# A change to a kernel

A Trainium2 kernel in raw Bass. Each change is traced through the code before it is run; then its result is given, and at the end why.

## The inputs

From the reference program:

~~~python
kernel_name = 'mk_prb_d1_jaxref_r8_9901a1'
~~~

The reference program's inputs, by name, type and shape:

~~~text
L0_attn_x: float32 [2, 512, 256]
L0_attn_Wq: float32 [256, 256]
L0_attn_Wk: float32 [256, 64]
L0_attn_Wv: float32 [256, 64]
L0_attn_Wo: float32 [256, 256]
L0_ffn_SU_ug: float32 [256]
L0_ffn_SU_dp: float32 [1024]
L0_ffn_Wscale_ug: float32 [2048]
L0_ffn_Wscale_dp: float32 [256]
L0_ffn_W_up: float32 [1024, 256]
L0_ffn_W_gate: float32 [1024, 256]
L0_ffn_W_down: float32 [256, 1024]
~~~

## The kernel

This version passes the check below.

~~~python
from contextlib import ExitStack
import concourse.bass as bass
from concourse import mybir
ALU = mybir.AluOpType
ACT = mybir.ActivationFunctionType
AX = mybir.AxisListType
F32 = mybir.dt.float32
F32R = mybir.dt.float32r
BF16 = mybir.dt.bfloat16
P = 128
B, S, E = 2, 512, 256
TOK = B * S
NH, NKV = 16, 4
D = E // NH
R = NH // NKV
F = 1024
KE = E // P
KF = F // P
C = S // P
T = TOK // P
NG = B * NKV
EPS = 1e-5
SCALE = float(D) ** -0.5
MASKED = -1.0e30
Q_PART = (0, 0, 0, 1, 1, 2)
K_PART = (0, 1, 2, 0, 1, 0)
TERMS = len(Q_PART)
MAX_ROW = TERMS * D
STACK = MAX_ROW + 2
PV_ORDER = (0, 1, 3, 2)
TILES = [(b, what) for b in range(B) for what in ("kv", "q0", "q1", "f0", "f1")]
TILE_BANK = (4, 5, 6, 7, 1, 0, 1, 2, 3, 0)
STACKED = [i for i, (b, what) in enumerate(TILES) if what[0] != "f"]
TURN_BANK = ((0, 1), (2, 3))
V_BANK = (0, 1)
HAD_BANK = (2, 3, 6, 7)
OPENING = [("T", 0), ("H", 0), (0,), (1,), ("T", 1), (2,), ("V", 0), (3,), (4,), (5,), ("F", 0), (6,),
           ("F", 1), (7,), (8,), ("F", 2), (9,), ("V", 1), ("F", 3)]
AHEAD = sum(step[0] == "F" for step in OPENING)
S_UNITS = [(3, (0, 1)), (3, (2, 3)), (0, (0, 1, 2, 3)), (1, (0, 1, 2, 3)), (2, (0, 1)), (2, (2, 3))]
NS = len(S_UNITS)
MT_UNIT = 2
NT = 5
FFN = [(b, n) for b in range(B) for n in range(KF)]
EARLY = 2
H_RING = 3
SLOTS = (NG - EARLY) * NT
PAUSE = 3 * KF
GU_RING = 4
def ffn_bank(u):
    return 4 + 2 * (u % 2)
def t_bank(i):
    return 4 + 2 * (i % 2)
def split_after(slot):
    n, r = divmod(slot + (2 if slot < PAUSE - 2 else 1), 3)
    return n if r == 0 else None
LAST_SPLIT = max(split_after(slot) or 0 for slot in range(SLOTS))
POOL_SPLITS = 2
def block_kernel(nc, x, xT, wqkv, wgu, wd, wo, vec, cst, yT, parts_dram):
    with ExitStack() as ctx:
        def sb(name, shape, dt, c=ctx):
            return c.enter_context(nc.sbuf_tensor(name, shape, dt))
        def sem(name):
            return ctx.enter_context(nc.semaphore(name))
        q_stack = sb("q_stack", [P, B * NH, S], BF16)
        k_stack = sb("k_stack", [P, NG, S], BF16)
        v_ones = sb("v_ones", [P, B, C, NKV, 32], F32)
        cst_sb = sb("cst_sb", [P, 3, P], F32)
        ident = cst_sb[:, 0, :]
        ident_bf = sb("ident_bf", [P, P], BF16)
        mask_bf = sb("mask_bf", [P, P], BF16)
        had = sb("had", [P, KE, E], F32R)
        vec_sb = sb("vec_sb", [P, 28], F32)
        su_ug = vec_sb[:, 0:2]
        s_gate_raw, s_up_raw = vec_sb[:, 2:10], vec_sb[:, 10:18]
        su_dp, s_dp_raw = vec_sb[:, 18:26], vec_sb[:, 26:28]
        s_gate = sb("s_gate", [P, KF], F32)
        s_up = sb("s_up", [P, KF], F32)
        s_dp = sb("s_dp", [P, KE], F32)
        half = sb("half", [P, 2], F32)
        table_warm = sb("table_warm", [P, 1], F32)
        stats = sb("stats", [P, T, 6], F32)
        mv = sb("mv", [P, T, 2], F32)
        var_eps = sb("var_eps", [P, T], F32)
        rstd = sb("rstd", [P, T], F32)
        rowmax = sb("rowmax", [P, NG, C, R], F32)
        negmax = sb("negmax", [P, NG, C, 2, R], BF16)
        negmaxT = sb("negmaxT", [2 * R, 2, S], BF16)
        recip = sb("recip", [P, C, R], F32)
        wd_b = sb("wd_b", [P, KF, E], F32)
        h_sb = [sb("h_b0", [P, KF, S], F32), None]
        with ExitStack() as c:
            xh = sb("xh", [P, KE, TOK // 2], F32R, c)
            xl = sb("xl", [P, KE, TOK // 2], F32R, c)
            xh1 = sb("xh1", [P, KE, TOK // 2], F32R, c)
            xl1 = sb("xl1", [P, KE, TOK // 2], F32R, c)
        xh, xl = [xh, xh1], [xl, xl1]
        h_sb[1] = sb("h_b1", [P, KF, S], F32)
        with ExitStack() as c:
            wd_a = sb("wd_a", [P, KF, E], F32, c)
        w2_h = sb("w2_h", [P, KF, E], F32R)
        with ExitStack() as c:
            x_sb = sb("x_sb", [P, T, E], F32, c)
        w2_l = sb("w2_l", [P, KF, E], F32R)
        with ExitStack() as c:
            part = sb("part", [P, len(STACKED), 3, S], BF16, c)
            rest = sb("rest", [P, 2, S], F32, c)
            vT = sb("vT", [P, B, S], F32, c)
            wqkv_sb = sb("wqkv_sb", [P, KE, 3 * P], F32, c)
            wqkv_h = sb("wqkv_h", [P, KE, 3 * P], F32R, c)
            wqkv_l = sb("wqkv_l", [P, KE, 3 * P], F32R, c)
            wgu_sb = sb("wgu_sb", [P, GU_RING, KE, 2 * P], F32, c)
            wgu_h = sb("wgu_h", [P, KE, 2 * F], F32R, c)
            wgu_l = sb("wgu_l", [P, KE, 2 * F], F32R, c)
            fh = sb("fh", [P, KE, TOK], F32R, c)
            fl = sb("fl", [P, KE, TOK], F32R, c)
            silu = sb("silu", [P, 2, S], F32, c)
            up = sb("up", [P, 2, S], F32, c)
        probs = sb("probs", [P, 2, NT, 2 * S], F32)
        acc = sb("acc", [P, KE, TOK], F32)
        o_sb = sb("o_sb", [P, T, E], F32)
        with ExitStack() as c:
            oT_sb = sb("oT_sb", [P, 2, S], F32, c)
        out_sb = sb("out_sb", [P, 2, S], F32)
        h_hi = sb("h_hi", [P, H_RING, S], F32R)
        h_lo = sb("h_lo", [P, H_RING, S], F32R)
        oh = sb("oh", [P, KE, TOK], F32R)
        ol = sb("ol", [P, KE, TOK], F32R)
        wo_sb = sb("wo_sb", [P, KE, E], F32)
        wo_h = sb("wo_h", [P, KE, E], F32R)
        wo_l = sb("wo_l", [P, KE, E], F32R)
        bank = ctx.enter_context(nc.psum_tensor("bank", [P, 8, S], F32))
        ld_x = [sem(f"ld_x{i}") for i in range(4)]
        ld_cst, ld_vec, ld_wqkv, ld_wd = sem("ld_cst"), sem("ld_vec"), sem("ld_wqkv"), sem("ld_wd")
        ld_wgu = [sem(f"ld_wgu{i}") for i in range(GU_RING)]
        ld_wo, ld_xT = sem("ld_wo"), sem("ld_xT")
        st_parts = [sem(f"st_parts{j}") for j in range(len(STACKED))]
        ld_stack = [sem(f"ld_stack{j}") for j in range(len(STACKED))]
        st_max = [sem(f"st_max{g}") for g in range(NG)]
        st_y = [sem(f"st_y{i}") for i in range(B * KE)]
        consts_cast = sem("consts_cast")
        scales_ready = sem("scales_ready")
        had_ready = sem("had_ready")
        filled = sem("filled")
        stat_done = sem("stat_done")
        rstd_done = sem("rstd_done")
        norm_done = sem("norm_done")
        xT_done = sem("xT_done")
        xh_done, xl_done = sem("xh_done"), sem("xl_done")
        wqkv_hi, wqkv_lo = sem("wqkv_hi"), sem("wqkv_lo")
        wgu_hi, wgu_lo = sem("wgu_hi"), sem("wgu_lo")
        tile_done = sem("tile_done")
        tile_first = sem("tile_first")
        tile_rest = sem("tile_rest")
        part_m, part_l = sem("part_m"), sem("part_l")
        vT_done = sem("vT_done")
        v_turned = sem("v_turned")
        v_ready = sem("v_ready")
        s_done = sem("s_done")
        max_done = sem("max_done")
        negmax_done = sem("negmax_done")
        negmaxT_done = sem("negmaxT_done")
        gate_done, up_done = sem("gate_done"), sem("up_done")
        silu_done, h_done = sem("silu_done"), sem("h_done")
        up_out = sem("up_out")
        stage_done = sem("stage_done")
        had_made, had_out = sem("had_made"), sem("had_out")
        w2_hi, w2_lo = sem("w2_hi"), sem("w2_lo")
        h_hi_done, h_lo_done = sem("h_hi_done"), sem("h_lo_done")
        h_used = sem("h_used")
        t_done = sem("t_done")
        exp_done = sem("exp_done")
        probs_masked = sem("probs_masked")
        pv_done = sem("pv_done")
        oT_out = sem("oT_out")
        o_turned = sem("o_turned")
        recip_done, o_done = sem("recip_done"), sem("o_done")
        acc_done = sem("acc_done")
        wo_hi, wo_lo = sem("wo_hi"), sem("wo_lo")
        ot_done = sem("ot_done")
        oh_done, ol_done = sem("oh_done"), sem("ol_done")
        attn_done = sem("attn_done")
        y_done = sem("y_done")
        block = ctx.enter_context(nc.Block())
        def toks(b):
            return slice(b * S, (b + 1) * S)
        @block.sync
        def _(sp):
            x_t = x.rearrange("(t p) e -> p t e", p=P)
            for i in range(2):
                sp.dma_start(x_sb[:, 2 * i:2 * i + 2, :], x_t[:, 2 * i:2 * i + 2, :]).then_inc(ld_x[i], 16)
            sp.dma_start(wd_b[:, :, :], wd.rearrange("(k p) n -> p k n", p=P)).then_inc(ld_wd, 16)
            sp.dma_start(wqkv_sb[:, :, :], wqkv.rearrange("(k p) n -> p k n", p=P)).then_inc(ld_wqkv, 16)
            for i in range(2, 4):
                sp.dma_start(x_sb[:, 2 * i:2 * i + 2, :], x_t[:, 2 * i:2 * i + 2, :]).then_inc(ld_x[i], 16)
            wgu_t = wgu.rearrange("(k p) n -> p k n", p=P)
            def load_gate_up(n):
                if n >= GU_RING:
                    sp.wait_ge(wgu_hi, n - GU_RING + 1)
                    sp.wait_ge(wgu_lo, n - GU_RING + 1)
                sp.dma_start(wgu_sb[:, n % GU_RING, :, :],
                             wgu_t[:, :, n * 2 * P:(n + 1) * 2 * P]).then_inc(ld_wgu[n % GU_RING], 16)
            for n in range(GU_RING):
                load_gate_up(n)
            def store_stack(j):
                b, what = TILES[STACKED[j]]
                sp.wait_ge(tile_first, STACKED[j] + 1)
                sp.wait_ge(part_m, j + 1)
                sp.wait_ge(part_l, j + 1)
                rows = slice(0, 64 if what == "kv" else P)
                sp.dma_start(parts_dram[j, rows], part[rows, j, :, :]).then_inc(st_parts[j], 16)
            def load_stack(j):
                b, what = TILES[STACKED[j]]
                sp.wait_ge(st_parts[j], 16)
                rows = slice(0, 64 if what == "kv" else P)
                src = parts_dram[j, rows].rearrange("(h d) a t -> a d h t", d=D)
                for blk in range(TERMS):
                    if what == "kv":
                        dst = k_stack[blk * D:(blk + 1) * D, b * NKV:(b + 1) * NKV, :]
                        a = K_PART[blk]
                    else:
                        h0 = b * NH + int(what[1]) * NH // 2
                        dst = q_stack[blk * D:(blk + 1) * D, h0:h0 + NH // 2, :]
                        a = Q_PART[blk]
                    sp.dma_start(dst, src[a]).then_inc(ld_stack[j], 16)
            store_stack(0)
            store_stack(1)
            load_gate_up(GU_RING)
            load_stack(0)
            store_stack(2)
            load_stack(1)
            load_gate_up(GU_RING + 1)
            load_stack(2)
            for n in range(GU_RING + 2, KF):
                load_gate_up(n)
            for j in range(3, 6):
                store_stack(j)
                if j > 3:
                    load_stack(j - 1)
            load_stack(5)
            for g in range(NG):
                sp.wait_ge(negmaxT_done, g + 1)
                for p in range(2):
                    sp.dma_start(q_stack[MAX_ROW + p:MAX_ROW + p + 1, g * R:(g + 1) * R, :],
                                 negmaxT[p * R:(p + 1) * R, g % 2, :]).then_inc(st_max[g], 16)
                if g == NG - EARLY - 1:
                    sp.wait_ge(h_done, len(FFN))
                    sp.dma_start(wo_sb[:, :, :], wo.rearrange("(k p) n -> p k n", p=P)).then_inc(ld_wo, 16)
                    sp.dma_start(acc[:, :, :], xT.rearrange("(k p) n -> p k n", p=P)).then_inc(ld_xT, 16)
            for i in range(B * KE):
                sp.wait_ge(y_done, i + 1)
                b, m = divmod(i, KE)
                sp.dma_start(yT[m * P:(m + 1) * P, toks(b)], out_sb[:, i % 2, :]).then_inc(st_y[i], 16)
            for i in range(B * KE):
                sp.wait_ge(st_y[i], 16)
        @block.gpsimd
        def _(pool):
            pool.memset(half[:, :], -0.5).then_inc(filled, 1)
            pool.wait_ge(filled, 1)
            pool.memset(v_ones[:, :, :, :, :], 1.0).then_inc(filled, 1)
            pool.wait_ge(filled, 2)
            for i in range(T // 2):
                pool.wait_ge(stat_done, 3 * (i + 1))
                pool.tensor_tensor(rstd[:, 2 * i:2 * i + 2], var_eps[:, 2 * i:2 * i + 2], half[:, :],
                                   ALU.pow).then_inc(rstd_done, 1)
                if i == 1:
                    pool.wait_ge(wqkv_hi, 1)
                    pool.wait_ge(ld_wqkv, 16)
                    pool.tensor_tensor(wqkv_l[:, :, :], wqkv_sb[:, :, :], wqkv_h[:, :, :].bitcast(F32),
                                       ALU.subtract).then_inc(wqkv_lo, 1)
            def gate_up_lo(n):
                pool.wait_ge(wgu_hi, n + 1)
                pool.wait_ge(ld_wgu[n % GU_RING], 16 * (n // GU_RING + 1))
                cols = slice(n * 2 * P, (n + 1) * 2 * P)
                pool.tensor_tensor(wgu_l[:, :, cols], wgu_sb[:, n % GU_RING, :, :],
                                   wgu_h[:, :, cols].bitcast(F32), ALU.subtract).then_inc(wgu_lo, 1)
            def hadamard_stage(s):
                src, dst = (wd_b, wd_a) if s % 2 else (wd_a, wd_b)
                if s:
                    pool.wait_ge(stage_done, 2 * s)
                else:
                    pool.wait_ge(had_out, 4)
                a = src[:, :, :].rearrange("p (u two w) n -> p two u (w n)", two=2, w=1 << s)
                o = dst[:, :, :].rearrange("p (u two w) n -> p two u (w n)", two=2, w=1 << s)
                pool.tensor_tensor(o[:, 0], a[:, 0], a[:, 1], ALU.add).then_inc(stage_done, 1)
                pool.tensor_tensor(o[:, 1], a[:, 0], a[:, 1], ALU.subtract).then_inc(stage_done, 1)
            for n in range(5):
                gate_up_lo(n)
            hadamard_stage(0)
            gate_up_lo(5)
            gate_up_lo(6)
            hadamard_stage(1)
            gate_up_lo(7)
            pool.wait_ge(wgu_lo, KF)
            pool.memset(k_stack[MAX_ROW:MAX_ROW + 2, :, :], 1.0).then_inc(filled, 1)
            pool.wait_ge(filled, 3)
            hadamard_stage(2)
            pool.wait_ge(w2_hi, 1)
            pool.tensor_tensor(w2_l[:, :, :], wd_b[:, :, :], w2_h[:, :, :].bitcast(F32),
                               ALU.subtract).then_inc(w2_lo, 1)
            for u in range(KF, len(FFN)):
                b, n = FFN[u]
                pool.wait_ge(h_done, KF)
                pool.wait_ge(silu_done, u + 1)
                pool.wait_ge(up_out, u - KF + 1)
                pool.tensor_tensor(h_sb[b][:, n, :], up[:, u % 2, :], silu[:, u % 2, :],
                                   ALU.mult).then_inc(h_done, 1)
            def split_h(i):
                pool.wait_ge(h_hi_done, i + 1)
                pool.tensor_tensor(h_lo[:, i, :], h_sb[0][:, i, :], h_hi[:, i, :].bitcast(F32),
                                   ALU.subtract).then_inc(h_lo_done, 1)
            for i in range(NG * NT):
                g, k = divmod(i, NT)
                pool.wait_ge(exp_done, i + 1)
                u = probs[:, g % 2, k, :]
                if k < 2:
                    v, pattern = u.rearrange("p (h q) -> p h q", h=2)[:, :, 0:P], [[0, 2], [1, P]]
                elif k < 4:
                    v = u.rearrange("p (h q) -> p h q", h=2)[:, :, 0:2 * P]
                    pattern = [[0, 2], [0, 2], [1, P]]
                else:
                    v, pattern = u.rearrange("p (h q) -> p h q", h=4)[:, :, 0:P], [[0, 4], [1, P]]
                pool.affine_select(out=v, in_=v, pattern=pattern, compare_op=ALU.is_ge, fill=0.0, base=0,
                                   channel_multiplier=-1).then_inc(probs_masked, 1)
                n = split_after(i - EARLY * NT)
                if n in range(POOL_SPLITS) and i >= EARLY * NT - 2:
                    split_h(n)
        @block.scalar
        def _(act):
            act.dma_start(cst_sb[:, :, :], cst.rearrange("(c p) n -> p c n", p=P)).then_inc(ld_cst, 16)
            act.dma_start(vec_sb[:, :], vec).then_inc(ld_vec, 16)
            act.wait_ge(ld_cst, 16)
            act.copy(ident_bf[:, :], ident).then_inc(consts_cast, 1)
            act.copy(mask_bf[:, :], cst_sb[:, 2, :]).then_inc(consts_cast, 1)
            def gate_up_hi(n):
                act.wait_ge(ld_wgu[n % GU_RING], 16 * (n // GU_RING + 1))
                act.copy(wgu_h[:, :, n * 2 * P:(n + 1) * 2 * P],
                         wgu_sb[:, n % GU_RING, :, :]).then_inc(wgu_hi, 1)
            def x_hi(b, k):
                act.wait_ge(xT_done, KE * b + k + 1)
                act.copy(xh[b][:, k, :], bank[:, TURN_BANK[b][k], :]).then_inc(xh_done, 1)
            def tile_hi(i):
                b, what = TILES[i]
                act.wait_ge(tile_done, i + 1)
                ps = bank[:, TILE_BANK[i], :]
                if what[0] == "f":
                    act.copy(fh[:, int(what[1]), toks(b)], ps).then_inc(tile_first, 1)
                    return
                j = STACKED.index(i)
                if what == "kv":
                    act.copy(vT[64:P, b, :], ps[64:P, :]).then_inc(vT_done, 1)
                    act.copy(part[0:64, j, 0, :], ps[0:64, :]).then_inc(tile_first, 1)
                else:
                    act.copy(part[:, j, 0, :], ps).then_inc(tile_first, 1)
            def mid_part(i):
                if TILES[i][1][0] == "f":
                    return
                j = STACKED.index(i)
                rows = slice(0, 64 if TILES[i][1] == "kv" else P)
                act.wait_ge(tile_rest, i + 1)
                act.copy(part[rows, j, 1, :], rest[rows, j % 2, :]).then_inc(part_m, 1)
            def gate(u):
                b, n = FFN[u]
                act.wait_ge(scales_ready, 3)
                act.wait_ge(gate_done, u + 1)
                if u >= 2:
                    act.wait_ge(h_done, u - 1)
                act.activation(silu[:, u % 2, :], bank[:, ffn_bank(u), :], ACT.Silu,
                               scale=s_gate[:, n:n + 1]).then_inc(silu_done, 1)
                if u == len(FFN) - 1:
                    act.activation(table_warm[:, :], half[:, 0:1], ACT.Exp)
                if b:
                    act.wait_ge(up_done, u + 1)
                    act.activation(up[:, u % 2, :], bank[:, ffn_bank(u) + 1, :], ACT.Copy,
                                   scale=s_up[:, n:n + 1]).then_inc(up_out, 1)
            last = None
            for kind, *at in OPENING:
                if kind == "T":
                    x_hi(at[0], 0)
                    x_hi(at[0], 1)
                    if at[0] == 0:
                        act.wait_ge(ld_wqkv, 16)
                        act.copy(wqkv_h[:, :, :], wqkv_sb[:, :, :]).then_inc(wqkv_hi, 1)
                    else:
                        gate_up_hi(0)
                        gate_up_hi(1)
                elif kind == "H":
                    for q in range(4):
                        act.wait_ge(had_made, q + 1)
                        act.copy(wd_a[:, 2 * q:2 * q + 2, :],
                                 bank[:, HAD_BANK[q], :].rearrange("p (k n) -> p k n", k=2)).then_inc(had_out, 1)
                elif kind == "F":
                    gate(at[0])
                elif kind != "V":
                    tile_hi(kind)
                    if last is not None:
                        mid_part(last)
                    last = kind
                    if kind in (4, 6):
                        gate_up_hi({4: 2, 6: 3}[kind])
                if kind == "F" and at[0] >= 2:
                    gate_up_hi(at[0] + 2)
            for u in range(AHEAD, len(FFN)):
                gate(u)
                if u + 2 < KF:
                    gate_up_hi(u + 2)
                if u == KF - 1:
                    act.wait_ge(stage_done, 6)
                    act.copy(w2_h[:, :, :], wd_b[:, :, :]).then_inc(w2_hi, 1)
            def exps(i):
                g, k = divmod(i, NT)
                act.wait_ge(t_done, i + 1)
                if g >= 2:
                    act.wait_ge(pv_done, C * (g - 2) + (1, 1, 3, 3, 4)[k])
                act.activation(probs[:, g % 2, k, :], bank[:, t_bank(i):t_bank(i) + 2, :], ACT.Exp,
                               scale=SCALE).then_inc(exp_done, 1)
            def split_h(i):
                b, n = divmod(i, KF)
                if i >= H_RING:
                    act.wait_ge(h_used, i - H_RING + 1)
                else:
                    act.wait_ge(h_done, len(FFN))
                act.copy(h_hi[:, i % H_RING, :], h_sb[b][:, n, :]).then_inc(h_hi_done, 1)
            act.wait_ge(wgu_lo, KF)
            for i in range(NG * NT):
                exps(i)
                slot = i - EARLY * NT
                if i == 9:
                    act.wait_ge(ld_wo, 16)
                    act.copy(wo_h[:, :, :], wo_sb[:, :, :]).then_inc(wo_hi, 1)
                if slot >= -2 and split_after(slot) is not None:
                    split_h(split_after(slot))
            def turned_hi(i):
                b, k = divmod(i, KE)
                act.wait_ge(ot_done, i + 1)
                act.copy(oh[:, k, toks(b)], bank[:, 4 + i, :]).then_inc(oh_done, 1)
            split_h(LAST_SPLIT + 1)
            turned_hi(0)
            turned_hi(1)
            for i in range(LAST_SPLIT + 2, B * KF):
                split_h(i)
            turned_hi(2)
            turned_hi(3)
        @block.vector
        def _(dve):
            def statistics(i):
                dve.wait_ge(ld_x[i], 16)
                for t in (2 * i, 2 * i + 1):
                    ins = dve.bn_stats(stats[:, t, :], x_sb[:, t, :])
                ins.then_inc(stat_done, 1)
                dve.wait_ge(stat_done, 3 * i + 1)
                for t in (2 * i, 2 * i + 1):
                    ins = dve.bn_aggr(mv[:, t, :], stats[:, t, :])
                ins.then_inc(stat_done, 1)
                dve.wait_ge(stat_done, 3 * i + 2)
                dve.tensor_scalar(var_eps[:, 2 * i:2 * i + 2], mv[:, 2 * i:2 * i + 2, 1], EPS, None,
                                  ALU.add).then_inc(stat_done, 1)
            def normalise(i):
                dve.wait_ge(rstd_done, i + 1)
                for t in (2 * i, 2 * i + 1):
                    dve.tensor_scalar(x_sb[:, t, :], x_sb[:, t, :], mv[:, t, 0:1], rstd[:, t:t + 1],
                                      ALU.subtract, ALU.mult).then_inc(norm_done, 1)
            def x_lo(b, k):
                dve.wait_ge(xh_done, KE * b + k + 1)
                dve.tensor_tensor(xl[b][:, k, :], bank[:, TURN_BANK[b][k], :], xh[b][:, k, :].bitcast(F32),
                                  ALU.subtract).then_inc(xl_done, 1)
            def tile_lo(i):
                b, what = TILES[i]
                dve.wait_ge(tile_first, i + 1)
                ps = bank[:, TILE_BANK[i], :]
                if what[0] == "f":
                    m = int(what[1])
                    dve.tensor_tensor(fl[:, m, toks(b)], ps, fh[:, m, toks(b)].bitcast(F32),
                                      ALU.subtract).then_inc(tile_rest, 1)
                    return
                j = STACKED.index(i)
                rows = slice(0, 64 if what == "kv" else P)
                if j >= 2:
                    dve.wait_ge(part_l, j - 1)
                dve.tensor_tensor(rest[rows, j % 2, :], ps[rows, :], part[rows, j, 0, :],
                                  ALU.subtract).then_inc(tile_rest, 1)
            def low_part(i):
                if TILES[i][1][0] == "f":
                    return
                j = STACKED.index(i)
                rows = slice(0, 64 if TILES[i][1] == "kv" else P)
                dve.wait_ge(part_m, j + 1)
                dve.tensor_tensor(part[rows, j, 2, :], rest[rows, j % 2, :], part[rows, j, 1, :],
                                  ALU.subtract).then_inc(part_l, 1)
            def v_out(b):
                dve.wait_ge(v_turned, b + 1)
                dve.wait_ge(filled, 2)
                dve.tensor_copy(v_ones[:, b, :, :, 0:D],
                                bank[:, V_BANK[b], 0:E].rearrange("p (c g d) -> p c g d", c=C, g=NKV)
                                ).then_inc(v_ready, 1)
            statistics(0)
            statistics(1)
            normalise(0)
            normalise(1)
            statistics(2)
            statistics(3)
            x_lo(0, 0)
            x_lo(0, 1)
            normalise(2)
            normalise(3)
            dve.wait_ge(ld_cst, 16)
            dve.wait_ge(ld_vec, 16)
            for k in range(KE):
                for m in range(KE):
                    dve.tensor_scalar(had[:, k, m * P:(m + 1) * P], cst_sb[:, 1, :], su_ug[:, k:k + 1],
                                      -1.0 if k and m else 1.0, ALU.mult, ALU.mult).then_inc(had_ready, 1)
            dve.tensor_scalar(s_gate[:, :], s_gate_raw, 1.0 / 16, None, ALU.mult).then_inc(scales_ready, 1)
            dve.scalar_tensor_tensor(s_up[:, :], s_up_raw, 1.0 / 16, su_dp, ALU.mult,
                                     ALU.mult).then_inc(scales_ready, 1)
            dve.tensor_scalar(s_dp[:, :], s_dp_raw, 1.0 / 32, None, ALU.mult).then_inc(scales_ready, 1)
            def gated(u):
                b, n = FFN[u]
                dve.wait_ge(up_done, u + 1)
                dve.wait_ge(silu_done, u + 1)
                dve.scalar_tensor_tensor(h_sb[b][:, n, :], bank[:, ffn_bank(u) + 1, :], s_up[:, n:n + 1],
                                         silu[:, u % 2, :], ALU.mult, ALU.mult).then_inc(h_done, 1)
            last = None
            for kind, *at in OPENING[1:]:
                if kind == "T":
                    x_lo(1, 0)
                    x_lo(1, 1)
                elif kind == "V":
                    v_out(at[0])
                elif kind == "F":
                    gated(at[0])
                elif kind != "H":
                    tile_lo(kind)
                    if last is not None:
                        low_part(last)
                    last = kind
            def unit_max(g, k):
                i = g * NS + k
                c, heads = S_UNITS[k]
                dve.wait_ge(s_done, i + 1)
                u = bank[:, 2 * (i % 2):2 * (i % 2) + 2, :]
                n = P * (c + 1)
                flat = u.rearrange("p u n -> p (u n)")
                if c < 2:
                    v = flat[:, 0:R * n].rearrange("p (h n) -> p h n", n=n)
                else:
                    v = u[:, :, 0:n]
                ins = dve.tensor_reduce(rowmax[:, g, c, heads[0]:heads[-1] + 1], v, AX.X, ALU.max)
                if k == MT_UNIT and g:
                    turned_max(g - 1, u[:, 1, :])
                    return
                ins.then_inc(max_done, 1)
            def turned_max(g, ps):
                if g >= 2:
                    dve.wait_ge(st_max[g - 2], 32)
                dve.tensor_copy(negmaxT[:, g % 2, :], ps.bitcast(BF16)[0:2 * R, 0:S]
                                ).then_inc(negmaxT_done, 1)
                dve.wait_ge(negmaxT_done, g + 1)
                dve.sem_inc(max_done, 1)
            def negated_max(g):
                dve.wait_ge(max_done, NS * (g + 1))
                dve.tensor_scalar(negmax[:, g, :, 0, :], rowmax[:, g, :, :], -1.0, None,
                                  ALU.mult).then_inc(negmax_done, 1)
                dve.wait_ge(negmax_done, 2 * g + 1)
                dve.scalar_tensor_tensor(negmax[:, g, :, 1, :], rowmax[:, g, :, :], -1.0,
                                         negmax[:, g, :, 0, :], ALU.mult, ALU.subtract
                                         ).then_inc(negmax_done, 1)
            for g in range(NG):
                for k in range(NS):
                    unit_max(g, k)
                    if k == 2 and 2 * g + AHEAD < KF:
                        gated(2 * g + AHEAD)
                negated_max(g)
                if 2 * g + AHEAD + 1 < KF:
                    gated(2 * g + AHEAD + 1)
            dve.wait_ge(s_done, NG * NS + 1)
            turned_max(NG - 1, bank[:, 1, :])
            def oT(g):
                dve.wait_ge(pv_done, C * (g + 1))
                dve.tensor_copy(oT_sb[:, g % 2, :], bank[:, 0, :]).then_inc(oT_out, 1)
            def normalised(g):
                b, kv = divmod(g, NKV)
                dve.wait_ge(o_turned, g + 1)
                v = bank[:, 1, :].rearrange("p (c r w) -> p c r w", c=C, r=R)
                dve.reciprocal(recip[:, :, :], v[:, :, :, D]).then_inc(recip_done, 1)
                dve.wait_ge(recip_done, g + 1)
                o = o_sb[:, b * C:(b + 1) * C, kv * R * D:(kv + 1) * R * D]
                dve.tensor_tensor(o.rearrange("p c (r d) -> p c r d", r=R), v[:, :, :, 0:D],
                                  recip[:, :, :].unsqueeze(3).to_broadcast([P, C, R, D]),
                                  ALU.mult).then_inc(o_done, 1)
            def split_h(i):
                b, n = divmod(i, KF)
                dve.wait_ge(h_hi_done, i + 1)
                dve.tensor_tensor(h_lo[:, i % H_RING, :], h_sb[b][:, n, :],
                                  h_hi[:, i % H_RING, :].bitcast(F32), ALU.subtract).then_inc(h_lo_done, 1)
            def add_ffn(b):
                dve.wait_ge(h_used, KF * (b + 1))
                dve.wait_ge(ld_xT, 16)
                for m in range(KE):
                    dve.scalar_tensor_tensor(acc[:, m, toks(b)], bank[:, 2 + m, :], s_dp[:, m:m + 1],
                                             acc[:, m, toks(b)], ALU.mult, ALU.add).then_inc(acc_done, 1)
            def turned_lo(i):
                b, k = divmod(i, KE)
                dve.wait_ge(oh_done, i + 1)
                dve.tensor_tensor(ol[:, k, toks(b)], bank[:, 4 + i, :], oh[:, k, toks(b)].bitcast(F32),
                                  ALU.subtract).then_inc(ol_done, 1)
            def result(i):
                b, m = divmod(i, KE)
                dve.wait_ge(attn_done, i + 1)
                dve.wait_ge(acc_done, i + 1)
                if i >= 2:
                    dve.wait_ge(st_y[i - 2], 16)
                dve.tensor_tensor(out_sb[:, i % 2, :], bank[:, 4 + i, :], acc[:, m, toks(b)],
                                  ALU.add).then_inc(y_done, 1)
            oT(0)
            dve.wait_ge(wo_hi, 1)
            dve.tensor_tensor(wo_l[:, :, :], wo_sb[:, :, :], wo_h[:, :, :].bitcast(F32),
                              ALU.subtract).then_inc(wo_lo, 1)
            for slot in range(SLOTS):
                g, k = divmod(slot + EARLY * NT, NT)
                if slot == 3:
                    normalised(0)
                if k == 3:
                    oT(g - 1)
                if slot == PAUSE:
                    add_ffn(0)
                if k == 4:
                    normalised(g - 1)
                if (split_after(slot) or 0) >= POOL_SPLITS:
                    split_h(split_after(slot))
            split_h(LAST_SPLIT + 1)
            turned_lo(0)
            turned_lo(1)
            oT(NG - 1)
            split_h(LAST_SPLIT + 2)
            normalised(NG - 1)
            for i in range(LAST_SPLIT + 3, B * KF):
                split_h(i)
            turned_lo(2)
            turned_lo(3)
            result(0)
            result(1)
            add_ffn(1)
            result(2)
            result(3)
        @block.tensor
        def _(pe):
            def three_passes(out, wh, wl, vh, vl, lo_there=None):
                n = len(wh)
                for k in range(n):
                    pe.matmul(out, wh[k], vh[k], start=k == 0, stop=False)
                    pe.matmul(out, wl[k], vh[k], start=False, stop=False)
                if lo_there:
                    pe.wait_ge(*lo_there)
                for k in range(n):
                    ins = pe.matmul(out, wh[k], vl[k], start=False, stop=k == n - 1)
                return ins
            def turn_x(b):
                if b:
                    pe.wait_ge(had_out, 2)
                for pair in range(C // 2):
                    pe.wait_ge(norm_done, b * C + 2 * (pair + 1))
                    for k in range(KE):
                        for c in (2 * pair, 2 * pair + 1):
                            ins = pe.transpose(bank[:, TURN_BANK[b][k], c * P:(c + 1) * P],
                                               x_sb[:, b * C + c, k * P:(k + 1) * P], ident)
                        if pair == C // 2 - 1:
                            ins.then_inc(xT_done, 1)
            def projection(i):
                b, what = TILES[i]
                if i in (2, 3):
                    pe.wait_ge(had_out, i + 1)
                elif i == 5:
                    pe.wait_ge(v_ready, 1)
                elif i == 6:
                    pe.wait_ge(tile_rest, 5)
                elif i == 7:
                    pe.wait_ge(xl_done, 2 * KE)
                elif i == 9:
                    pe.wait_ge(vT_done, 2)
                    pe.wait_ge(tile_rest, 6)
                ks = range(KE)
                pe.wait_ge(xh_done, KE * (b + 1))
                if what[0] == "f":
                    pe.wait_ge(had_ready, KE * KE)
                    pe.wait_ge(xl_done, KE * (b + 1))
                    m = slice(int(what[1]) * P, (int(what[1]) + 1) * P)
                    out = bank[:, TILE_BANK[i], :]
                    for k in ks:
                        pe.matmul(out, had[:, k, m], xh[b][:, k, :], start=k == 0, stop=False)
                        ins = pe.matmul(out, had[:, k, m], xl[b][:, k, :], start=False, stop=k == KE - 1)
                else:
                    pe.wait_ge(wqkv_lo, 1)
                    m = {"q0": 0, "q1": 1, "kv": 2}[what]
                    m = slice(m * P, (m + 1) * P)
                    ins = three_passes(bank[:, TILE_BANK[i], :], [wqkv_h[:, k, m] for k in ks],
                                       [wqkv_l[:, k, m] for k in ks], [xh[b][:, k, :] for k in ks],
                                       [xl[b][:, k, :] for k in ks], (xl_done, KE * (b + 1)))
                ins.then_inc(tile_done, 1)
            def turn_v(b):
                pe.wait_ge(vT_done, b + 1)
                pe.wait_ge(*((tile_rest, 7) if b else (xl_done, KE)))
                for c in range(C):
                    ins = pe.transpose(bank[:, V_BANK[b], c * 64:(c + 1) * 64],
                                       vT[64:P, b, c * P:(c + 1) * P], ident[64:P, 64:P])
                ins.then_inc(v_turned, 1)
            def gate_or_up(u, which):
                b, n = FFN[u]
                if which == 0:
                    pe.wait_ge(wgu_lo, n + 1)
                    pe.wait_ge(tile_rest, len(TILES) // B * (b + 1))
                    if u >= 2:
                        pe.wait_ge(silu_done, u - 1)
                elif u >= KF + 2:
                    pe.wait_ge(up_out, u - KF - 1)
                elif u >= 2:
                    pe.wait_ge(h_done, u - 1)
                m = slice((2 * n + which) * P, (2 * n + which + 1) * P)
                ks = range(KE)
                ins = three_passes(bank[:, ffn_bank(u) + which, :], [wgu_h[:, k, m] for k in ks],
                                   [wgu_l[:, k, m] for k in ks], [fh[:, k, toks(b)] for k in ks],
                                   [fl[:, k, toks(b)] for k in ks])
                ins.then_inc(up_done if which else gate_done, 1)
            def hadamard():
                pe.wait_ge(ld_wd, 16)
                for q in range(4):
                    for j in (2 * q, 2 * q + 1):
                        ins = pe.matmul(bank[:, HAD_BANK[q], (j % 2) * E:(j % 2 + 1) * E], cst_sb[:, 1, :],
                                        wd_b[:, j, :], start=True, stop=True)
                    ins.then_inc(had_made, 1)
            def turn_max(g, out):
                pe.wait_ge(negmax_done, 2 * (g + 1))
                for c in range(C):
                    ins = pe.transpose(out.bitcast(BF16)[0:2 * R, c * P:(c + 1) * P],
                                       negmax[:, g, c, :, :].rearrange("p a r -> p (a r)"), ident_bf[:, :])
                return ins
            def scores(g, k):
                b, kv = divmod(g, NKV)
                i = g * NS + k
                c, heads = S_UNITS[k]
                n = P * (c + 1)
                if i >= 2:
                    pe.wait_ge(max_done, i - 1)
                if k == 0:
                    pe.wait_ge(ld_stack[3 * b], 16 * TERMS)
                    pe.wait_ge(ld_stack[3 * b + 1 + kv // 2], 16 * TERMS)
                if k == MT_UNIT and g:
                    turn_max(g - 1, bank[:, 2 * (i % 2) + 1, :])
                u = bank[:, 2 * (i % 2):2 * (i % 2) + 2, :].rearrange("p u n -> p (u n)")
                for a, r in enumerate(heads):
                    at = a * (n if c < 2 else S)
                    pe.matmul(u[:, at:at + n], q_stack[0:MAX_ROW, g * R + r, c * P:(c + 1) * P],
                              k_stack[0:MAX_ROW, g, 0:n], start=True, stop=False)
                    ins = pe.matmul(u[:, at + n - P:at + n], ident_bf[:, :], mask_bf[:, :],
                                    start=False, stop=True)
                ins.then_inc(s_done, 1)
            def transposed_scores(g, k):
                i = g * NT + k
                if i >= 2:
                    pe.wait_ge(exp_done, i - 1)
                else:
                    pe.wait_ge(silu_done, len(FFN))
                    pe.wait_ge(up_out, KF)
                if k == 0:
                    pe.wait_ge(st_max[g], 32)
                    pe.wait_ge(filled, 3)
                u = bank[:, t_bank(i):t_bank(i) + 2, :].rearrange("p u n -> p (u n)")
                if k < 2:
                    blocks = [(2 * k + a, 0, a * S) for a in range(2)]
                elif k < 4:
                    blocks = [(2 * (k - 2) + a, j, a * S + at) for a in range(2) for j, at in ((3, 0), (1, P))]
                else:
                    blocks = [(a, 2, a * 2 * P) for a in range(R)]
                for r, j, at in blocks:
                    ins = pe.matmul(u[:, at:at + S - j * P], k_stack[0:STACK, g, j * P:(j + 1) * P],
                                    q_stack[0:STACK, g * R + r, j * P:S], start=True, stop=True)
                ins.then_inc(t_done, 1)
            def weighted_values(g, j):
                b, kv = divmod(g, NKV)
                pe.wait_ge(probs_masked, g * NT + {0: 2, 1: 4, 3: 4, 2: 5}[j])
                if j == 0 and g:
                    pe.wait_ge(oT_out, g)
                for r in range(R):
                    unit, at = {0: (r // 2, r % 2 * S), 1: (2 + r // 2, r % 2 * S + P),
                                3: (2 + r // 2, r % 2 * S), 2: (4, r * 2 * P)}[j]
                    ins = pe.matmul(bank[32 * r:32 * (r + 1), 0, j * P:S], v_ones[:, b, j, kv, :],
                                    probs[:, g % 2, unit, at:at + S - j * P], start=j == 0, stop=j == 2,
                                    skip_group_check=True)
                ins.then_inc(pv_done, 1)
            def turn_o(g):
                pe.wait_ge(oT_out, g + 1)
                if g:
                    pe.wait_ge(o_done, g)
                for c in range(C):
                    ins = pe.transpose(bank[:, 1, c * P:(c + 1) * P], oT_sb[:, g % 2, c * P:(c + 1) * P], ident)
                ins.then_inc(o_turned, 1)
            def down():
                for b in range(B):
                    if b:
                        pe.wait_ge(acc_done, KE * b)
                    for n in range(KF):
                        i = b * KF + n
                        pe.wait_ge(h_hi_done, i + 1)
                        pe.wait_ge(h_lo_done, i + 1)
                        hi, lo = h_hi[:, i % H_RING, :], h_lo[:, i % H_RING, :]
                        for m in range(KE):
                            out, ms = bank[:, 2 + m, :], slice(m * P, (m + 1) * P)
                            pe.matmul(out, w2_h[:, n, ms], hi, start=n == 0, stop=False)
                            yield
                            pe.matmul(out, w2_l[:, n, ms], hi, start=False, stop=False)
                            yield
                            ins = pe.matmul(out, w2_h[:, n, ms], lo, start=False, stop=n == KF - 1)
                            if m == KE - 1:
                                ins.then_inc(h_used, 1)
                            yield
            def turn_attention(b):
                pe.wait_ge(o_done, NKV * (b + 1))
                pe.wait_ge(exp_done, NG * NT - 1 + b)
                for k in range(KE):
                    for c in range(C):
                        ins = pe.transpose(bank[:, 4 + KE * b + k, c * P:(c + 1) * P],
                                           o_sb[:, b * C + c, k * P:(k + 1) * P], ident)
                    ins.then_inc(ot_done, 1)
            def project_out(b):
                pe.wait_ge(ol_done, KE * (b + 1))
                pe.wait_ge(wo_lo, 1)
                ks = range(KE)
                for m in range(KE):
                    ms = slice(m * P, (m + 1) * P)
                    three_passes(bank[:, 4 + KE * b + m, :], [wo_h[:, k, ms] for k in ks],
                                 [wo_l[:, k, ms] for k in ks], [oh[:, k, toks(b)] for k in ks],
                                 [ol[:, k, toks(b)] for k in ks]).then_inc(attn_done, 1)
            pe.wait_ge(ld_cst, 16)
            for kind, *at in OPENING:
                if kind == "T":
                    turn_x(at[0])
                elif kind == "H":
                    hadamard()
                elif kind == "V":
                    turn_v(at[0])
                elif kind == "F":
                    gate_or_up(at[0], 0)
                    gate_or_up(at[0], 1)
                else:
                    projection(kind)
            pe.wait_ge(consts_cast, 2)
            pe.wait_ge(v_ready, 2)
            pe.wait_ge(tile_rest, len(TILES))
            for g in range(NG):
                for k in range(NS):
                    scores(g, k)
                    u = 2 * g + AHEAD + k // 3
                    if u < len(FFN):
                        if k in (1, 2, 3, 5):
                            gate_or_up(u, k in (2, 5))
                    elif k < NT:
                        transposed_scores(g - (NG - EARLY), k)
            pe.wait_ge(max_done, NG * NS - 1)
            weighted_values(0, 0)
            weighted_values(0, 1)
            pe.wait_ge(max_done, NG * NS)
            turn_max(NG - 1, bank[:, 1, :]).then_inc(s_done, 1)
            weighted_values(0, 3)
            weighted_values(0, 2)
            steps = down()
            pe.wait_ge(w2_lo, 1)
            for slot in range(SLOTS):
                g, k = divmod(slot + EARLY * NT, NT)
                if slot == 3:
                    pe.wait_ge(negmaxT_done, NG)
                    turn_o(0)
                transposed_scores(g, k)
                if slot != PAUSE:
                    next(steps)
                    next(steps)
                if k == 0:
                    weighted_values(g - 1, 0)
                if k == 1:
                    weighted_values(g - 1, 1)
                if k == 2:
                    weighted_values(g - 1, 3)
                    weighted_values(g - 1, 2)
                if k == 4:
                    turn_o(g - 1)
            for _ in range(4):
                next(steps)
            turn_attention(0)
            for j in PV_ORDER:
                weighted_values(NG - 1, j)
            for _ in range(8):
                next(steps)
            turn_o(NG - 1)
            for _ in range(8):
                next(steps)
            turn_attention(1)
            project_out(0)
            for _ in steps:
                pass
            project_out(1)
def kernel(L0_attn_x, L0_attn_Wq, L0_attn_Wk, L0_attn_Wv, L0_attn_Wo, L0_ffn_SU_ug, L0_ffn_SU_dp,
           L0_ffn_Wscale_ug, L0_ffn_Wscale_dp, L0_ffn_W_up, L0_ffn_W_gate, L0_ffn_W_down):
    import numpy as np
    import concourse.bacc as bacc
    from concourse.bass_utils import run_bass_kernel_spmd
    def tiles(v):
        return np.asarray(v).reshape(-1, P).T
    x = np.ascontiguousarray(L0_attn_x).reshape(TOK, E)
    gate_up = np.stack([np.asarray(L0_ffn_W_gate).reshape(KF, P, E), np.asarray(L0_ffn_W_up).reshape(KF, P, E)], 1)
    wscale = np.asarray(L0_ffn_Wscale_ug)
    i = np.arange(P)
    hadamard = np.array([[1.0]], np.float32)
    while hadamard.shape[0] < P:
        hadamard = np.block([[hadamard, hadamard], [hadamard, -hadamard]])
    constants = np.concatenate([np.eye(P), hadamard, np.where(i[None, :] > i[:, None], MASKED, 0.0)], 0)
    arrays = {
        "x": x,
        "xT": x.T,
        "wqkv": np.concatenate([np.asarray(a) for a in (L0_attn_Wq, L0_attn_Wk, L0_attn_Wv)], 1),
        "wgu": gate_up.reshape(2 * F, E).T,
        "wd": np.asarray(L0_ffn_W_down).T,
        "wo": np.asarray(L0_attn_Wo),
        "vec": np.concatenate([tiles(L0_ffn_SU_ug), tiles(wscale[F:]), tiles(wscale[:F]), tiles(L0_ffn_SU_dp),
                               tiles(L0_ffn_Wscale_dp)], 1),
        "cst": constants.astype(np.float32),
    }
    arrays = {name: np.ascontiguousarray(a) for name, a in arrays.items()}
    nc = bacc.Bacc("TRN2", target_bir_lowering=False, num_devices=1)
    ins = [nc.dram_tensor(f"in_{name}", a.shape, mybir.dt.from_np(a.dtype), kind="ExternalInput").ap()
           for name, a in arrays.items()]
    out = nc.dram_tensor("out_yT", (E, TOK), F32, kind="ExternalOutput").ap()
    parts = nc.dram_tensor("parts", (6, P, 3, S), BF16, kind="Internal").ap()
    block_kernel(nc, *ins, out, parts)
    r = run_bass_kernel_spmd(nc, [{f"in_{name}": a for name, a in arrays.items()}], core_ids=[0])
    return np.ascontiguousarray(r.results[0]["out_yT"].T).reshape(B, S, E)
~~~

## The check

Each version is built for the chip and then run in the instruction-level simulator with its race detector on. The run must end, and the outputs must be finite and agree with the reference within bounds. A version can fail by a data race, a semaphore race, a deadlock, NaN or inf, wrong values, a read of memory that it has not written, or a refusal by the build. The simulator fills memory that was never written with NaN and refuses most reads of bytes that still belong to an earlier tile. The race detector takes semaphore waits and drains, with what follows from them, as order. Queue order serves between TensorE's matmuls and transposes, except in the row-tile case below; on another engine it does not order a compute instruction's write after an earlier compute instruction's read, whatever the distance. It also counts as data races, when nothing orders them, two engines on one PSUM bank and 32-partition quadrant, reads included; two matmuls from different row tiles of one tiling mode into one bank and quadrant; and two Pool instructions in which different Q7 cores both read or both write the same 16 partitions, the cores being counted from each operand's start partition. A wait on an engine's compute instruction covers its earlier compute instructions. Most reads of SBUF or PSUM bytes last written under another tensor's name are refused, padding included.

## Change 1, to the kernel above

~~~diff
--- before.py
+++ after.py
@@ -52,8 +52,8 @@
 def t_bank(i):
     return 4 + 2 * (i % 2)
 def split_after(slot):
-    n, r = divmod(slot + (2 if slot < PAUSE - 2 else 1), 3)
-    return n if r == 0 else None
+    n, r = divmod(slot + 4, 3)
+    return n if r == 0 and n >= 0 else None
 LAST_SPLIT = max(split_after(slot) or 0 for slot in range(SLOTS))
 POOL_SPLITS = 2
 def block_kernel(nc, x, xT, wqkv, wgu, wd, wo, vec, cst, yT, parts_dram):
@@ -323,7 +323,7 @@
                 pool.affine_select(out=v, in_=v, pattern=pattern, compare_op=ALU.is_ge, fill=0.0, base=0,
                                    channel_multiplier=-1).then_inc(probs_masked, 1)
                 n = split_after(i - EARLY * NT)
-                if n in range(POOL_SPLITS) and i >= EARLY * NT - 2:
+                if n in range(POOL_SPLITS):
                     split_h(n)
         @block.scalar
         def _(act):
@@ -428,7 +428,7 @@
                 if i == 9:
                     act.wait_ge(ld_wo, 16)
                     act.copy(wo_h[:, :, :], wo_sb[:, :, :]).then_inc(wo_hi, 1)
-                if slot >= -2 and split_after(slot) is not None:
+                if split_after(slot) is not None:
                     split_h(split_after(slot))
             def turned_hi(i):
                 b, k = divmod(i, KE)
@@ -621,7 +621,7 @@
                     normalised(0)
                 if k == 3:
                     oT(g - 1)
-                if slot == PAUSE:
+                if slot == PAUSE - 1:
                     add_ffn(0)
                 if k == 4:
                     normalised(g - 1)
~~~

### Trace

1. Hunks in order.
 - `split_after`: now `divmod(slot + 4, 3)` with `n >= 0`. It moves every h split (`h_hi`, `h_lo`, `h_hi_done`, `h_lo_done`) and changes `LAST_SPLIT`.
 - Pool: the guard `i >= EARLY * NT - 2` goes; splits 0 and 1 move.
 - ACT: the guard `slot >= -2` goes.
 - DVE: `add_ffn(0)` moves from slot 24 to slot 23 (banks 2 and 3, `acc`, `acc_done`).

2. Slots. `SLOTS` is 30. Before: n = 0 at slot -2, 1 at 1, 2 at 4, up to 7 at 19, then 8 at 23, 9 at 26, 10 at 29. After: n = 3n-4, so 0 at -4 (i=6), 1 at -1 (i=9), 2 at 2 (i=12), 7 at 17, 8 at 20, 11 at 29. `LAST_SPLIT` goes from 10 to 11. Slots -10 and -7 give n = -2 and -1, both None, so the removed guards are replaced by `n >= 0`.

3. Do early splits touch live bytes? `h_hi` and `h_lo` lie, by the scope sums, at offsets 61440 to 73728 of the reused region, inside `wgu_l` (60416 to 76800). ACT split 0 at i=6 runs `act.wait_ge(h_done, len(FFN))`. The sixteenth `h_done` follows `up_out` and so `up_done` of the last gate/up matmul; the old readers are finished.

4. Can ACT hang at i=6? `h_done` 16 comes from Pool's loop for u = 8..15, which needs ACT's `gate` calls, all before the exps, and DVE's first eight `h_done`. It precedes Pool's masks. At i=9 ACT waits `ld_wo`, as before; that needs `negmaxT_done` 6, supplied during scores group 6. No cycle here.

5. Ring reuse. Split n>=3 waits `h_used >= n-2`. PE step n-3 ends at slot 3n-7 for n<=10, before slot 3n-4. Split 11 at slot 29 waits for 9: n=8 occupies slots 25 to 27. Satisfied.

6. `add_ffn(0)` at slot 23 waits `h_used` 8, completed by PE's second step in slot 23, whose splits came at slot 17. PE's next write of banks 2 and 3, at slot 25, waits `acc_done` 2. Both directions are ordered.

7. Tail. ACT split 12 needs `h_used` 10, met by step 59, one of the four steps before `turn_attention(0)`. Those reach n=10, already split. The next eight reach n=11, split at slot 29. DVE then does 12, 13 and 14, 15, with `oT(7)` before 13, so `turn_o(7)` can run. The last eight finish n=12. No deadlock.

8. `h_lo_done` has two incrementing engines: Pool for splits 0 and 1, DVE from 2 on. PE waits `pe.wait_ge(h_lo_done, i + 1)`. Can DVE's split 2 overtake Pool's split 1? Formerly ACT did split 2 after `exps(14)`, which needs `t_done` 15 from PE slot 4; PE slot 3 had already waited `h_lo_done` 2, so Pool's split 1 was complete.

9. Now split 2 follows `exps(12)`: `t_done` 13 from PE slot 2, and `pv_done` 3. PE before that has passed `h_lo_done >= 1` (slot 0) and, through `weighted_values(1, 1)` in slot 1, `probs_masked >= 9`. Mask 9 is Pool's i=8. Pool's split 1 comes after the i=9 mask, which increments to 10. So nothing up to this point includes it.

10. Other closers? DVE before split 2 holds `oT(0)` (`pv_done` 4, masks up to 5) and `wo_lo`. `h_hi_done` 3 orders ACT's copies, not Pool's subtract. The first mask wait covering Pool work past split 1 is `weighted_values(2, 0)`, needing 12, in slot 5. At slot 3 PE waits `h_lo_done >= 2` for n=1: Pool's 0 plus DVE's 2 can meet it while Pool is still writing `h_lo[:, 1, :]`. PE slot 2 ends with `probs_masked >= 10`, which is still the mask before the split.

11. The Trainium skill states that engines run in parallel and synchronise only through semaphores, so slack in time gives no order. The wait for 2 has two unordered increments able to meet it; an early read of `h_lo[:, 1, :]` would be the consequence. Values may well come out right in the simulated timing, but the semaphore race is present on the ordering graph. It ranks first: deadlock, aliasing and the bank accesses closed. Forecast: semaphore race on `h_lo_done`.

Verdict before the run: it fails with a semaphore race (chance of passing: 10 in 100).

### Result

The version failed with a semaphore race.

~~~text
SemaphoreRace: DVE (I-952) increments semaphore 175:h_lo_done from 2 to 3 and is not ordered after PE (I-1928)'s wait for it >= 2, which can be met by Pool (I-289) (incremented it to 2) and also by this update: on hardware the wait may pass after either.
~~~

## Trying a fix

Steps 8 to 10 name this fault. In the message, DVE I-952 (2 to 3) is split 2, Pool I-289 is split 1, and PE I-1928 is the wait for n=1. Before its first split, DVE must wait for both Pool splits.

~~~diff
--- before.py
+++ after.py
@@ -591,4 +591,6 @@
                 b, n = divmod(i, KF)
                 dve.wait_ge(h_hi_done, i + 1)
+                if i == POOL_SPLITS:
+                    dve.wait_ge(h_lo_done, POOL_SPLITS)
                 dve.tensor_tensor(h_lo[:, i % H_RING, :], h_sb[b][:, n, :],
                                   h_hi[:, i % H_RING, :].bitcast(F32), ALU.subtract).then_inc(h_lo_done, 1)
~~~

DVE's increments to 3 and beyond now follow the two Pool increments that PE's wait for 2 counts, so none can replace them. Pool's split 1 needs `exp_done` 10 and `h_hi_done` 2, neither of which rests on DVE's slot 2, so the new wait closes no cycle. Ring reuse, `add_ffn(0)` and the tail recount cleanly. A second fault hidden by the moved schedule is the remaining risk. Chance of passing: 90 in 100.

The patched version passed the check.

The run confirms that the wait removes the race and starts no deadlock in the simulator; the patched version was not run on a chip. The patch cures the fault with one wait and keeps the whole change. It gives up the freedom of DVE to begin split 2 before Pool ends split 1. A second semaphore for Pool's splits would be another mend, but PE's waits would have to be divided too.

## Why change 1 failed

The rule behind the message: an increment that a wait did not count, but that could meet it in place of one it counted, must be ordered after that wait, or after the increments it counted. Before the change, split 2 followed `exps(14)`, hence PE's slot 4, behind its wait of slot 3. Slot 2 lies ahead of that wait, and nothing else put split 2 behind Pool's split 1. The Trainium skill's architecture page says engines run in parallel and synchronise only through semaphores, so on a chip PE could read `h_lo[:, 1, :]` before Pool has finished it (not run).

The trace in hindsight. Steps 8 to 10 decided it, and their recount holds: split 1 at i=9, split 2 at i=12, and the mask waits up to slot 3 all ahead of split 1. Step 2's "n = 3n-4" is a slip for slot = 3n-4; the slots it lists are right. Step 1's "every h split" goes too far: splits 14 and 15 keep their place in the tail.

The patched version adds only a wait, so its pass agrees with steps 3 to 7 on region reuse, the ring, `add_ffn(0)` and deadlock. The early read in step 11 is a possible consequence that no run shows.

To carry over. When a change moves an increment on a counting semaphore that several engines raise, check for each wait that does not count it, but that it could meet in place of a counted one, that it still comes after that wait, or after the increments that the wait counts, by a chain of waits or drains, or by one engine's own order, as where both increments are on its compute instructions, and not by slot distance. Recount which of the consumer's waits the moved work is ordered behind.
